# A change to a kernel

A Trainium2 kernel in raw Bass. Each change is traced through the code before it is run; then its result is given, and at the end why.

## The inputs

From the reference program:

~~~python
kernel_name = 'mk_flamingo_gated_d4_seqx_r8_4993b7'
~~~

The reference program's inputs, by name, type and shape:

~~~text
x: float32 [8, 128, 256]
ctx_2048: float32 [8, 128, 256]
mask_BxS2_bk0: bool [8, 128]
g_xattn: float32 [4]
g_ffn: float32 [4]
L0_xattn_Wq: float32 [256, 256]
L0_xattn_Wg: float32 [256, 256]
L0_xattn_bg: float32 [256]
L0_xattn_Wkv: float32 [512, 256]
L0_xattn_Wo: float32 [256, 256]
L0_ffn_Wr: float32 [256, 8]
L0_ffn_br: float32 [8]
L0_ffn_Wd: float32 [8, 256, 16]
L0_ffn_bd: float32 [8, 16]
L0_ffn_Wu: float32 [8, 16, 256]
L0_ffn_bu: float32 [8, 256]
L1_xattn_gamma: float32 []
L1_ffn_shared_w1: float32 [2, 256, 176]
L1_ffn_shared_b1: float32 [2, 176]
L1_ffn_shared_w2: float32 [2, 176, 256]
L1_ffn_shared_b2: float32 [2, 256]
L1_ffn_routed_w1: float32 [16, 256, 176]
L1_ffn_routed_b1: float32 [16, 176]
L1_ffn_routed_w2: float32 [16, 176, 256]
L1_ffn_routed_b2: float32 [16, 256]
L1_ffn_centroids: float32 [16, 256]
L1_ffn_bias: float32 [16]
L2_ffn_gate_w: float32 [704, 256]
L2_ffn_up_w: float32 [704, 256]
L2_ffn_down_w: float32 [256, 704]
L2_ffn_gate_s: float32 [704]
L2_ffn_up_s: float32 [704]
L2_ffn_down_s: float32 [256]
L3_xattn_w: float32 [256]
L3_xattn_u: float32 [256]
L3_ffn_router_w: float32 [8, 256]
L3_ffn_experts_down: float32 [8, 256, 16]
L3_ffn_experts_up: float32 [8, 16, 256]
~~~

## The kernel

This version passes the check below. Parts that the changes do not touch are left out, as marked.

~~~python
from contextlib import ExitStack
import numpy as np
import concourse.bass as bass
from concourse import mybir
ALU = mybir.AluOpType
ACT = mybir.ActivationFunctionType
F32 = mybir.dt.float32
F32R = mybir.dt.float32r
U8 = mybir.dt.uint8
AX_X = mybir.AxisListType.X
P = 128
NB = 8
D = 256
KC = D // P
G = 4
NG = NB // G
# ... lines 17 to 19 left out
class Machine:
    def __init__(self, nc, ctx, dram):
        self.nc, self.ctx, self.dram = nc, ctx, dram
        self.X = self.sb("X", [P, NB, D])
# ... lines 24 to 33 left out
        self.xn = self.sb("xn", [P, G, D])
        self.xn_all = self.sb("xn_all", [P, NB, D])
# ... lines 36 to 42 left out
        self.arena_f = self.sb("arena_f", [P, ARENA_F])
# ... lines 44 to 48 left out
        self.x_done = self.sem("x_done")
        self.x_in = [self.sem(f"x_in{g}") for g in range(NG)]
        self.vector_steps = self.sem("vector_steps")
        self.steps = 0
        self.norm_mv, self.norm_veps = self.sem("norm_mv"), self.sem("norm_veps")
        self.norm_rstd, self.norm_xn = self.sem("norm_rstd"), self.sem("norm_xn")
# ... lines 55 to 60 left out
    def step(self, instruction):
        instruction.then_inc(self.vector_steps, 1)
        self.steps += 1
    def wait_steps(self, dve):
        dve.wait_ge(self.vector_steps, self.steps)
# ... lines 66 to 91 left out
class Norm:
    def __init__(self, m, stage):
        self.m, self.stage = m, stage
        self.passed = stage * NG
        self.mv, self.veps, self.rstd, self.xn = m.norm_mv, m.norm_veps, m.norm_rstd, m.norm_xn
    def xn_at(self, n):
        return G * self.passed + n
# ... lines 99 to 101 left out
    def moments(self, dve, g):
        m = self.m
        for j in range(G):
            if self.stage:
                dve.wait_ge(m.x_done, m.x_at(self.stage - 1, G * g + j + 1))
            else:
                dve.wait_ge(m.x_in[g], 16)
            m.step(dve.bn_stats(m.stats[:, j, :], m.X[:, G * g + j, :]))
# ... lines 110 to 112 left out
    def scale(self, dve, g, out):
        m = self.m
        dve.wait_ge(self.rstd, self.passed + g + 1)
        for j in range(G):
            b = G * g + j
            dve.tensor_scalar(out(j), m.X[:, b, :], m.mv[:, j, 0:1], m.rstd[:, j:j + 1],
                              ALU.subtract, ALU.mult).then_inc(self.xn, 1)
    def gpsimd(self, pool, g):
        m = self.m
        pool.wait_ge(self.mv, self.xn_at(G * g + G))
        pool.tensor_scalar(m.veps[:, :], m.mv[:, :, 1], LN_EPS, None, ALU.add).then_inc(self.veps, 1)
        pool.wait_ge(self.veps, self.passed + g + 1)
        pool.tensor_tensor(m.rstd[:, :], m.veps[:, :], m.minus_half[:, 0:G], ALU.pow).then_inc(self.rstd, 1)
class Transposed:
    def __init__(self, m, banks, norm, hi=None, lo=None):
        self.m, self.banks, self.norm = m, banks, norm
# ... lines 129 to 135 left out
    def tensor(self, pe, g, xn):
        pe.wait_ge(self.norm.xn, self.norm.xn_at(G * g + G))
        for c in range(KC):
            for j in range(G):
                mm = pe.transpose(self.banks[g][c][:, j * P:(j + 1) * P], xn(j)[:, c * P:(c + 1) * P], self.m.ident)
# ... lines 141 to 167 left out
def l0_attention(m, stage):
    HD = 16
    s = lambda name: m.sem(f"l0a_{name}")
    norm = Norm(m, stage)
# ... lines 172 to 195 left out
    xn = [m.xn, m.work([P, G, D])]
# ... lines 197 to 210 left out
    out_bank = lambda j: m.bank[6 + j % 2][:, 0:D]
    def load(sp):
# ... lines 213 to 216 left out
        sp.dma_start(m.X[:, 0:G, :], x[:, 0:G, :]).then_inc(m.x_in[0], 16)
# ... lines 218 to 221 left out
        sp.dma_start(m.X[:, G:NB, :], x[:, G:NB, :]).then_inc(m.x_in[1], 16)
# ... lines 223 to 269 left out
    def vector(dve, next_moments, next_head):
# ... lines 271 to 274 left out
        def keys(g):
            for j in range(G):
# ... lines 277 to 279 left out
                dve.scalar_tensor_tensor(k_feat[:, j, :], kv_bank[j % 2][:, 0:D], 0.0, k_exp[:, j, :], ALU.max, ALU.add).then_inc(k_ready, 1)
        def queries(g):
# ... lines 282 to 286 left out
            for c in range(KC):
# ... lines 288 to 290 left out
                dve.scalar_tensor_tensor(q_feat[:, c, :], q_bank[c][:, :], 0.0, q_exp[:, c, :], ALU.max, ALU.add).then_inc(q_ready, 1)
            dve.wait_ge(bg_in, 16)
            for h in range(0, G, 2):
                dve.wait_ge(g_proj, G * g + h + 2)
                dve.tensor_tensor(g_sum[:, h:h + 2, :], m.bank[6 + h // 2][:, :].rearrange("p (j n) -> p j n", j=2),
                                  bg[:, :].unsqueeze(1).broadcast_to((P, 2, D)), ALU.add).then_inc(g_sum_ready, 1)
# ... lines 297 to 303 left out
        def attention(g):
            for j in range(G):
                dve.wait_ge(num_ready, G * g + j + 1)
                m.step(dve.tensor_scalar(z_den[:, j, :, :], num_bank(j)[:, :, P:P + 8], 1e-6, None, ALU.add))
# ... lines 308 to 315 left out
                dve.scalar_tensor_tensor(gated[:, j, :], g_tanh[:, j, :], 1.0, attn[:, j, :], ALU.add, ALU.mult).then_inc(gated_ready, 1)
        def outputs(g):
# ... lines 318 to 321 left out
            for j in range(G):
                dve.wait_ge(out_ready, G * g + j + 1)
                dve.scalar_tensor_tensor(m.X[:, G * g + j, :], out_bank(j), half_tg[:, 0:1], m.X[:, G * g + j, :],
                                         ALU.mult, ALU.add).then_inc(m.x_done, 1)
# ... lines 326 to 329 left out
        norm.vector(dve, 0, lambda j: xn[0][:, j, :])
# ... lines 331 to 334 left out
        for g in range(NG):
            queries(g)
            if g + 1 < NG:
                norm.vector(dve, g + 1, lambda j: xn[1][:, j, :])
# ... lines 339 to 343 left out
    def tensor(pe):
# ... lines 345 to 358 left out
        def queries(g):
            xt.tensor(pe, g, lambda j: xn[g][:, j, :])
# ... lines 361 to 365 left out
                mm.then_inc(q_proj, 1)
            after(pe, m.x_done, m.x_at(stage, G * g))
            for j in range(G):
                for c in range(KC):
                    mm = split_matmul(pe, g_bank(j), (m.xt_hi[:, c, j, :], m.xt_lo[:, c, j, :]), w("g", c), c == 0, c == KC - 1)
                mm.then_inc(g_proj, 1)
        def summaries(g):
            for j in range(G):
                pe.wait_ge(k_ready, G * g + (G if j < 2 else j + 1))
                pe.wait_ge(v_ready, G * g + (G if j < 2 else j + 1))
                if j >= 2:
                    pe.wait_ge(summary_ready, G * g + j - 1)
                for c in range(KC):
                    mm = pe.matmul(sum_bank(j)[:, c, 0:P + 1], k_feat[:, j, c * P:(c + 1) * P], v_one[:, j, c, :], start=True, stop=True)
                mm.then_inc(kv_sum, 1)
        def attention(g):
            pe.wait_ge(q_ready, KC * g + KC)
            for j in range(G):
                pe.wait_ge(summary_ready, G * g + j + 1)
                if j >= 2:
                    pe.wait_ge(attn_ready, G * g + j - 1)
                for c in range(KC):
                    mm = pe.matmul(num_bank(j)[:, c, 0:P + 8], q_feat[:, c, j * P:(j + 1) * P], summary[:, j, c, :], start=True, stop=True)
                mm.then_inc(num_ready, 1)
        def outputs(g):
            for j in range(G):
                pe.wait_ge(gated_ready, G * g + j + 1)
                if j >= 2:
                    pe.wait_ge(gt_lo_ready, G * g + j - 1)
                for c in range(KC):
                    mm = pe.transpose(gt_bank(j)[:, c, :], gated[:, j, c * P:(c + 1) * P], m.ident)
                mm.then_inc(gt_raw, 1)
            for j in range(G):
                pe.wait_ge(gt_lo_ready, G * g + j + 1)
                if j >= 2:
                    pe.wait_ge(m.x_done, m.x_at(stage, G * g + j - 1))
                for c in range(KC):
                    mm = split_matmul(pe, out_bank(j), (gt_hi[:, j, c, :], gt_lo[:, j, c, :]), w("o", c), c == 0, c == KC - 1)
                mm.then_inc(out_ready, 1)
        pe.wait_ge(w_lo_ready, 1)
        keys(0)
        pe.wait_ge(m.const_in, 32)
        for g in range(NG):
            queries(g)
            summaries(g)
            attention(g)
            if g + 1 < NG:
                keys(g + 1)
            outputs(g)
    return {"load": load, "gpsimd": gpsimd, "scalar": scalar, "vector": vector, "tensor": tensor}
def adapters(m, stage, name, first):
    E, R, K = 8, 16, 2
    BONUS = 3.0 * (1.0 - 1 / 625)
    ER = E * R
    s = lambda x: m.sem(f"{name}_{x}")
    gate = m.tg[:, 4:5] if first else m.tg[:, 7:8]
    norm = Norm(m, stage)
    xt = Transposed(m, [[m.bank[4], m.bank[5]], [m.bank[6], m.bank[7]]], norm,
                    lambda g, c: m.xt_hi[:, c, G * g:G * g + G, :], lambda g, c: m.xt_lo[:, c, G * g:G * g + G, :])
    W = m.sb(f"{name}_w", [P, KC, ER + E])
    W_hi = m.sb(f"{name}_w_hi", [P, KC, ER + E], F32R)
    W_lo = m.sb(f"{name}_w_lo", [P, KC, ER + E], F32R)
    up = m.sb(f"{name}_up", [P, D])
    if first:
        bias = m.sb(f"{name}_bias", [P, ER + E])
        up_bias = m.sb(f"{name}_up_bias", [E, D])
    per_group = lambda shape: [m.work(shape) for _ in range(NG)]
    xn = [m.xn, m.work([P, G, D])]
    proj = per_group([P, G, ER + E])
    logits = per_group([P, G, 2 * E])
    top = per_group([P, G, 8])
    chosen = per_group([P, G, 8])
    marked = per_group([P, G, 2 * E])
    mask = per_group([P, G, E])
    shifted = per_group([P, G, E])
    expd = per_group([P, G, E])
    kept = per_group([P, G, E])
    total = per_group([P, G])
    inv = per_group([P, G])
    weight = per_group([P, G, E])
# ... lines 446 to 452 stand in the diff
    hidden_ready = s("hidden")
    turned, turned_ready, out_ready = s("turned"), s("turned_copy"), s("out")
    proj_bank = lambda j: m.bank[j][:, 0:ER + E]
    turn_bank = lambda j: m.bank[6 + j % 2]
    out_bank = lambda j: m.bank[j][:, 0:D]
    LOADS = 4 if first else 2
    def load(sp):
        sp.dma_start(W[:, :, :], m.dram[f"{name}_w"].rearrange("p (c n) -> p c n", c=KC)).then_inc(loaded, 16)
        sp.dma_start(up[:, :], m.dram[f"{name}_up"]).then_inc(loaded, 16)
        if first:
            sp.dma_start(bias[:, :], m.dram[f"{name}_bias"].broadcast_to((P, ER + E))).then_inc(loaded, 16)
            sp.dma_start(up_bias[:, :], m.dram[f"{name}_up_bias"]).then_inc(loaded, 16)
    def gpsimd(pool):
        pool.wait_ge(loaded, 16 * LOADS)
        pool.tensor_copy(W_hi[:, :, :], W[:, :, :]).then_inc(w_parts, 1)
        pool.wait_ge(w_parts, 1)
        pool.tensor_tensor(W_lo[:, :, :], W[:, :, :], f(W_hi[:, :, :]), ALU.subtract).then_inc(w_parts, 1)
        norm.gpsimd(pool, 0)
        pool.wait_ge(m.x_done, m.x_at(stage, 0))
        for g in range(NG):
            pool.memset(logits[g][:, :, E:2 * E], -BIG).then_inc(pads, 1)
            pool.memset(chosen[g][:, :, :], -BIG).then_inc(pads, 1)
        norm.gpsimd(pool, 1)
    def scalar(act):
        def project(g):
            if not first:
                for j in range(G):
                    act.wait_ge(projected, G * g + j + 1)
                    act.activation(proj[g][:, j, :], proj_bank(j), ACT.Copy).then_inc(proj_ready, 1)
        def exponentials(g):
            act.wait_ge(shifted_ready, g + 1)
            act.activation(expd[g][:, :, :], shifted[g][:, :, :], ACT.Exp).then_inc(exp_ready, 1)
        def turn(g):
            for j in range(G):
                act.wait_ge(turned, G * g + j + 1)
                act.activation(hidden_t[g][:, j, :], turn_bank(j)[:, 0:P], ACT.Copy).then_inc(turned_ready, 1)
                if first:
                    act.activation(weight_t[g][:, j, :], turn_bank(j)[0:E, D:D + P], ACT.Copy).then_inc(turned_ready, 1)
        act.wait_ge(m.x_done, m.x_at(stage, 0))
        xt.scalar(act, 0)
        project(0)
        xt.scalar(act, 1)
        exponentials(0)
        project(1)
        turn(0)
        exponentials(1)
        turn(1)
    def head(dve):
        norm.scale(dve, 0, lambda j: xn[0][:, j, :])
    def vector(dve, next_moments, next_head):
        def project(g):
            if first:
                for j in range(G):
                    dve.wait_ge(projected, G * g + j + 1)
                    dve.tensor_tensor(proj[g][:, j, :], proj_bank(j), bias[:, :], ALU.add).then_inc(proj_ready, 1)
        def route(g):
            dve.wait_ge(proj_ready, G * g + G)
            dve.wait_ge(pads, 2 * NG)
            m.step(dve.tensor_scalar(logits[g][:, :, 0:E], proj[g][:, :, ER:ER + E], BONUS if first else 0.0, None, ALU.add))
            m.wait_steps(dve)
            for j in range(G):
                m.step(dve.max(top[g][:, j, :], logits[g][:, j, :]))
            m.wait_steps(dve)
            m.step(dve.tensor_copy(chosen[g][:, :, 0:K], top[g][:, :, 0:K]))
            dve.tensor_tensor(shifted[g][:, :, :], logits[g][:, :, 0:E], top[g][:, :, 0:1].broadcast_to((P, G, E)), ALU.subtract).then_inc(shifted_ready, 1)
            m.wait_steps(dve)
            for j in range(G):
                m.step(dve.match_replace(marked[g][:, j, :], chosen[g][:, j, :], logits[g][:, j, :], BIG))
            m.wait_steps(dve)
            m.step(dve.tensor_tensor(mask[g][:, :, :], marked[g][:, :, 0:E], logits[g][:, :, 0:E], ALU.not_equal))
            m.wait_steps(dve)
            dve.wait_ge(exp_ready, g + 1)
            m.step(dve.tensor_tensor(kept[g][:, :, :], expd[g][:, :, :], mask[g][:, :, :], ALU.mult))
            m.wait_steps(dve)
            m.step(dve.reduce_sum(total[g][:, :], kept[g][:, :, :], AX_X))
            m.wait_steps(dve)
            m.step(dve.reciprocal(inv[g][:, :], total[g][:, :]))
            m.wait_steps(dve)
            m.step(dve.tensor_tensor(weight[g][:, :, :], kept[g][:, :, :], inv[g][:, :].unsqueeze(2).broadcast_to((P, G, E)), ALU.mult))
            m.wait_steps(dve)
            for j in range(G):
                spread = weight[g][:, j, :].unsqueeze(2).broadcast_to((P, E, R))
                down = proj[g][:, j, 0:ER].rearrange("p (e r) -> p e r", e=E)
                into = hidden[g][:, j, :].rearrange("p (e r) -> p e r", e=E)
                if first:
                    dve.scalar_tensor_tensor(into, down, 0.0, spread, ALU.max, ALU.mult).then_inc(hidden_ready, 1)
                else:
                    dve.tensor_tensor(into, down, spread, ALU.mult).then_inc(hidden_ready, 1)
        def outputs(g):
# ... lines 542 to 558 stand in the diff
        route(1)
        outputs(0)
        next_moments(dve, 0)
        next_head(dve)
        outputs(1)
    def tensor(pe):
        def project(g):
            pe.wait_ge(xt.lo_ready, xt.lo_at(g + 1))
            for j in range(G):
                after(pe, proj_ready, G * (g - 1) + j + 1)
                for c in range(KC):
                    mm = split_matmul(pe, proj_bank(j), (m.xt_hi[:, c, G * g + j, :], m.xt_lo[:, c, G * g + j, :]), (W_hi[:, c, :], W_lo[:, c, :]), c == 0, c == KC - 1)
                mm.then_inc(projected, 1)
        def outputs(g):
            for j in range(G):
                pe.wait_ge(hidden_ready, G * g + j + 1)
                after(pe, turned_ready, (1 + first) * (G * g + j - 1))
                mm = pe.transpose(turn_bank(j)[:, 0:P], hidden[g][:, j, :], m.ident)
                if first:
                    mm = pe.transpose(turn_bank(j)[0:E, D:D + P], weight[g][:, j, :], m.ident)
                mm.then_inc(turned, 1)
            pe.wait_ge(proj_ready, NB)
            for j in range(G):
                pe.wait_ge(turned_ready, (1 + first) * (G * g + j + 1))
                if g:
                    pe.wait_ge(m.x_done, m.x_at(stage, G * (g - 1) + j + 1))
                mm = pe.matmul(out_bank(j), hidden_t[g][:, j, :], up[:, :], start=True, stop=not first)
                if first:
                    mm = pe.matmul(out_bank(j), weight_t[g][:, j, :], up_bias[:, :], start=False, stop=True)
                mm.then_inc(out_ready, 1)
        pe.wait_ge(w_parts, 2)
        pe.wait_ge(loaded, 16 * LOADS)
        pe.wait_ge(m.x_done, m.x_at(stage, 0))
        for g in range(NG):
            xt.tensor(pe, g, lambda j: xn[g][:, j, :])
            project(g)
        for g in range(NG):
            outputs(g)
    return {"load": load, "moments": norm.moments, "head": head, "gpsimd": gpsimd, "scalar": scalar, "vector": vector, "tensor": tensor}
def l1_attention(m, stage):
    H, HD, STACK = 8, 16, 48
    s = lambda x: m.sem(f"l1a_{x}")
    norm = Norm(m, stage)
    sel_raw = m.xn_all[:, :, :].rearrange("p b d -> p (b d)").rearrange("p (k q n) -> p k q n", k=4, q=4)
    sel = m.sb("l1a_sel", [P, 4, 4, P], F32R)
    gamma = m.sb("l1a_gamma", [P, 1])
    scale = m.work([P, 1])
    q_hi = m.xt_hi[:, :, :, :].rearrange("p c b n -> p (c b n)").rearrange("p (b d) -> p b d", b=NB)
    q_lo = m.xt_lo[:, :, :, :].rearrange("p c b n -> p (c b n)").rearrange("p (b d) -> p b d", b=NB)
    k_hi = [ring[:, 2 * D:3 * D] for ring in m.ring_hi]
    k_lo = [ring[:, 2 * D:3 * D] for ring in m.ring_lo]
    k_stack = [m.work([P, 4, D], F32R) for _ in range(2)]
    q_stack = [m.work([P, 4, D], F32R) for _ in range(2)]
    lower = [m.work([H, D], F32R) for _ in range(2)]
    v_hi = m.work([P, 2, KC, H, 2 * HD], F32R)
    v_lo = m.work([P, 2, KC, H, 2 * HD], F32R)
    maxima = [m.work([P, KC, H]) for _ in range(2)]
    PB = 3
    probs = m.work([P, PB, KC, D])
    by_chunk = lambda ring: ring[:, 0:2 * D].rearrange("p (k n) -> p k n", k=KC)
    p_hi = [by_chunk(m.ring_hi[0]), by_chunk(m.ring_hi[1]), m.work([P, KC, D], F32R)]
    p_lo = [by_chunk(m.ring_lo[0]), by_chunk(m.ring_lo[1]), m.work([P, KC, D], F32R)]
    o_raw = m.work([P, 2, D])
    o_hi = m.work([P, 2, D], F32R)
    o_lo = m.work([P, 2, D], F32R)
    out_sel_raw = m.work([P, 2, 2, P])
    out_sel = m.work([P, 2, 2, P], F32R)
    inv = m.work([P, D])
    ratio = m.work([P, D])
    sel_in, sel_ready = s("sel_in"), s("sel")
    k_hi_ready, k_split, v_ready, ones_ready, q_hi_ready, q_split = s("k_hi"), s("k_split"), s("v"), s("ones"), s("q_hi"), s("q_split")
    k_raw, q_raw, k_stacked, q_stacked = s("k_raw"), s("q_raw"), s("k_stacked"), s("q_stacked")
    scored, max_ready, max_turned, lower_ready, row_in = s("scored"), s("max"), s("max_turned"), s("lower"), s("row_in")
    lowered, exp_ready, p_split, summed = s("lowered"), s("exp"), s("p_split"), s("summed")
    out_sel_in, out_sel_ready, v_hi_ready = s("out_sel_in"), s("out_sel"), s("v_hi")
    taken, o_hi_ready, o_split, placed = s("taken"), s("o_hi"), s("o_split"), s("placed")
    k_bank, q_bank = [m.bank[2], m.bank[7]], [m.bank[3], m.bank[6]]
    LAG, LAG_V = 0, 3
    values = lambda b: m.CT[:, :, b, :].rearrange("p c (h d) -> p c h d", h=H)
    def load(sp):
        sp.dma_start(sel_raw[:, :, :, :], m.dram["l1a_sel"].rearrange("p (k q n) -> p k q n", k=4, q=4)).then_inc(sel_in, 16)
        sp.dma_start(gamma[:, :], m.dram["l1a_gamma"].broadcast_to((P, 1))).then_inc(sel_in, 16)
    def sync(sp):
        sp.wait_ge(m.x_done, m.x_at(stage, 0))
# ... lines 643 to 648 left out
    def gpsimd(pool):
# ... lines 650 to 652 left out
        pool.wait_ge(m.x_done, m.x_at(stage, 0))
        pool.wait_ge(m.const_in, 32)
        for part, one in ((v_hi, 1.0), (v_lo, 0.0)):
            rows = part[:, :, :, :, HD:2 * HD].rearrange("p n c h d -> p (n c h) d")
            pool.tensor_scalar(rows, m.minus_half[:, 0:1].unsqueeze(2).broadcast_to((P, 2 * KC * H, HD)), 0.0, one, ALU.mult, ALU.add).then_inc(ones_ready, 1)
        def low_parts(b):
# ... lines 659 to 661 left out
            pool.tensor_tensor(q_lo[:, b, :], m.xn_all[:, b, :], f(q_hi[:, b, :]), ALU.subtract).then_inc(q_split, 1)
# ... lines 663 to 680 left out
    def head(dve):
        dve.wait_ge(sel_ready, 1)
        norm.scale(dve, 0, lambda j: m.xn_all[:, j, :])
    def vector(dve, next_moments, next_head):
        norm.vector(dve, 1, lambda j: m.xn_all[:, G + j, :])
# ... lines 686 to 701 left out
        def take(b, pair):
            dve.wait_ge(summed, H * b + 2 * pair + 2)
# ... lines 704 to 706 left out
        def add(b):
# ... lines 708 to 712 left out
            dve.scalar_tensor_tensor(m.X[:, b, :], ratio[:, :], scale[:, 0:1], m.X[:, b, :], ALU.mult, ALU.add).then_inc(m.x_done, 1)
        for b in range(NB + 2):
# ... lines 715 to 727 left out
            if b >= 2:
                add(b - 2)
# ... lines 730 to 734 left out
    def scalar(act):
# ... lines 736 to 738 left out
        act.wait_ge(m.x_done, m.x_at(stage, 0))
        def high_parts(b):
            after(act, k_raw, 2 * (b - 1))
            act.activation(k_hi[b % 2], m.CN[:, b, :], ACT.Copy).then_inc(k_hi_ready, 1)
            act.wait_ge(norm.xn, norm.xn_at(b + 1))
            act.activation(q_hi[:, b, :], m.xn_all[:, b, :], ACT.Copy).then_inc(q_hi_ready, 1)
        def value_high_parts(b):
            after(act, summed, H * (b - 1))
# ... lines 747 to 752 left out
        def exps(b, heads):
            for h in heads:
                act.wait_ge(lowered, H * b + h + 1)
                after(act, summed, H * b + h + 1 - PB)
# ... lines 757 to 780 left out
    def tensor(pe):
        pe.wait_ge(sel_ready, 1)
        pe.wait_ge(m.x_done, m.x_at(stage, 0))
        pe.wait_ge(ones_ready, 2)
        def stacks(b, half):
            if b and half:
                pe.wait_ge(lower_ready, b)
                pe.wait_ge(m.x_done, m.x_at(stage, max(b - 2, 0)))
# ... lines 789 to 816 left out
        def products(b, h):
# ... lines 818 to 827 left out
            mm.then_inc(summed, 1)
        def place(b):
            pe.wait_ge(out_sel_ready, 1)
            pe.wait_ge(o_split, b + 1)
            pe.wait_ge(m.x_done, m.x_at(stage, b))
# ... lines 833 to 858 left out
def feed_forward(m, stage, name, chunks, experts):
# ... lines 860 to 862 left out
    norm = Norm(m, stage)
    xt = Transposed(m, [[m.bank[4], m.bank[5]], [m.bank[6], m.bank[7]]], norm,
                    lambda g, c: m.xt_hi[:, c, G * g:G * g + G, :], lambda g, c: m.xt_lo[:, c, G * g:G * g + G, :])
    gate = m.tg[:, 5:6] if experts else m.tg[:, 6:7]
    IN = 3 * P if experts else 4 * P
    COLS = IN + D
    LOADED = COLS + 1 if experts else COLS
# ... lines 870 to 874 left out
    summed = m.work([P, NB, D])
# ... lines 876 to 878 left out
    if experts:
# ... lines 880 to 909 left out
    side = lambda t: slice(G * t, G * t + G)
# ... lines 911 to 914 left out
    def load(sp):
        if experts:
# ... lines 917 to 920 left out
        else:
            sp.dma_start(scales[:, :, :], m.dram[f"{name}_scales"].rearrange("p (k n) -> p k n", k=2)).then_inc(cols_in, 16)
            sp.dma_start(out_scale[:, :], m.dram[f"{name}_out_scale"].broadcast_to((P, D))).then_inc(cols_in, 16)
    def sync(sp):
        sp.wait_ge(m.x_done, m.x_at(stage - 1, 0))
        def chunk(c, even_odd):
            after(sp, out_lo, c - 1)
            sp.dma_start(raw[even_odd][:, 0:LOADED], m.dram[f"{name}_w"][c, :, :]).then_inc(w_in[even_odd], 16)
        over_chunks(sp, chunks, chunk)
    def gpsimd(pool):
        norm.gpsimd(pool, 0)
        if experts:
            pool.wait_ge(cols_in, 48)
            for tile, h, l in ((cen[:, :, :], cen_hi[:, :, :], cen_lo[:, :, :]), (b2[:, :], b2_hi[:, :], b2_lo[:, :])):
                pool.tensor_copy(h, tile).then_inc(small_parts, 1)
            pool.wait_ge(small_parts, 2)
            for tile, h, l in ((cen[:, :, :], cen_hi[:, :, :], cen_lo[:, :, :]), (b2[:, :], b2_hi[:, :], b2_lo[:, :])):
                pool.tensor_tensor(l, tile, f(h), ALU.subtract).then_inc(small_parts, 1)
            pool.wait_ge(m.x_done, m.x_at(stage, 0))
            pool.memset(score[:, :, E:E + 8], -BIG).then_inc(pads, 1)
            pool.memset(chosen[:, :, :], -BIG).then_inc(pads, 1)
            pool.memset(gates[:, :, E:GE], 1.0).then_inc(pads, 1)
        norm.gpsimd(pool, 1)
        def low_in(c, n):
            pool.wait_ge(in_hi, c + 1)
            pool.tensor_tensor(lo[n][:, 0:IN], raw[n][:, 0:IN], f(hi[n][:, 0:IN]), ALU.subtract).then_inc(in_lo, 1)
        def chunk(c, n):
            if not is_last(c):
                low_in(c + 1, 1 - n)
            pool.wait_ge(out_hi, c + 1)
            pool.tensor_tensor(lo[n][:, IN:COLS], raw[n][:, IN:COLS], f(hi[n][:, IN:COLS]), ALU.subtract).then_inc(out_lo, 1)
        low_in(0, 0)
        over_chunks(pool, chunks, chunk)
    def scalar(act):
        def high_in(c, n):
            act.wait_ge(w_in[n], 8 * (c - n) + 16)
            after(act, h_raw, 2 * (c - 1))
            act.activation(hi[n][:, 0:IN], raw[n][:, 0:IN], ACT.Copy).then_inc(in_hi, 1)
        act.wait_ge(m.x_done, m.x_at(stage, 0))
        high_in(0, 0)
        for g in range(NG):
            xt.scalar(act, g)
        if experts:
            for g in range(NG):
                act.wait_ge(routed, g + 1)
                act.activation(th[:, side(g), :], m.bank[2 + g][:, 0:G * E].rearrange("p (j e) -> p j e", j=G), ACT.Tanh, scale=0.5).then_inc(th_ready, 1)
            for g in range(NG):
                act.wait_ge(turned, g + 1)
                act.activation(gates_t[:, side(g), :], wide(m.bank[2 + g])[0:2 * GE, :, :], ACT.Copy).then_inc(gates_t_ready, 1)
        def chunk(c, n):
            for t in range(2):
                act.wait_ge(h_raw, 2 * c + t + 1)
                after(act, gated_ready, 2 * (c - 1) + t + 1)
                if experts:
                    act.activation(hidden[:, side(t), :], wide(m.bank[t]), ACT.Relu, bias=raw[n][:, COLS:LOADED]).then_inc(h_ready, 1)
                else:
                    act.wait_ge(factors_ready, 1)
                    act.activation(hidden[:, side(t), :], wide(m.bank[t]), ACT.Tanh, scale=half[:, c:c + 1]).then_inc(h_ready, 1)
                    act.wait_ge(u_raw, 2 * c + t + 1)
                    act.activation(up[:, side(t), :], wide(m.bank[2 + t]), ACT.Copy, scale=factors[:, 1, c:c + 1]).then_inc(u_ready, 1)
            if not is_last(c):
                high_in(c + 1, 1 - n)
            after(act, used, c - 1)
            act.activation(hi[n][:, IN:COLS], raw[n][:, IN:COLS], ACT.Copy).then_inc(out_hi, 1)
            for t in range(2):
                act.wait_ge(gated_ready, 2 * c + t + 1)
                act.activation(h_hi[n][:, side(t), :], gated[:, side(t), :], ACT.Copy).then_inc(h_hi_ready, 1)
        over_chunks(act, chunks, chunk)
    def head(dve):
        norm.scale(dve, 0, lambda j: m.xn_all[:, j, :])
    def vector(dve, next_moments, next_head):
        dve.wait_ge(cols_in, 48 if experts else 32)
        if experts:
            m.step(dve.tensor_scalar(bias[:, :], bias[:, :], 0.5, None, ALU.add))
        else:
            m.step(dve.tensor_scalar(half[:, :], scales[:, 0, :], 0.5, None, ALU.mult))
            m.wait_steps(dve)
            dve.tensor_tensor(factors[:, 1, :], half[:, :], scales[:, 1, :], ALU.mult).then_inc(factors_ready, 1)
        norm.moments(dve, 1)
        xt.vector(dve, 0)
# ... lines 1001 to 1006 stand in the diff
            m.step(dve.scalar_tensor_tensor(score[:, :, 0:E], th[:, :, :], 0.5, bias[:, :].unsqueeze(1).broadcast_to((P, NB, E)), ALU.mult, ALU.add))
            m.wait_steps(dve)
            for b in range(NB):
                m.step(dve.max(top[:, b, :], score[:, b, :]))
            m.wait_steps(dve)
            m.step(dve.tensor_copy(chosen[:, :, 0:K], top[:, :, 0:K]))
            m.wait_steps(dve)
            for b in range(NB):
                m.step(dve.match_replace(marked[:, b, :], chosen[:, b, :], score[:, b, :], BIG))
            m.wait_steps(dve)
            m.step(dve.tensor_tensor(mask[:, :, :], marked[:, :, 0:E], score[:, :, 0:E], ALU.not_equal))
            m.wait_steps(dve)
            m.step(dve.tensor_tensor(kept[:, :, :], score[:, :, 0:E], mask[:, :, :], ALU.mult))
            m.wait_steps(dve)
            m.step(dve.reduce_sum(total[:, :], kept[:, :, :], AX_X))
            m.wait_steps(dve)
            m.step(dve.tensor_scalar(guarded[:, :], total[:, :], 1e-8, None, ALU.max))
            m.wait_steps(dve)
            m.step(dve.reciprocal(inv[:, :], guarded[:, :]))
            m.wait_steps(dve)
            m.step(dve.tensor_tensor(gates[:, :, 0:E], kept[:, :, :], inv[:, :].unsqueeze(2).broadcast_to((P, NB, E)), ALU.mult))
            m.wait_steps(dve)
            m.step(dve.tensor_copy(parts[:, :, 0, :], gates[:, :, :]))
            m.wait_steps(dve)
            dve.tensor_tensor(parts[:, :, 1, :], gates[:, :, :], f(parts[:, :, 0, :]), ALU.subtract).then_inc(gates_lo, 1)
        def chunk(c, n):
            for t in range(2):
                dve.wait_ge(h_ready, 2 * c + t + 1)
                after(dve, h_lo_ready, 2 * (c - 1) + t + 1)
                if experts:
                    dve.wait_ge(u_raw, 2 * c + t + 1)
                    dve.tensor_tensor(gated[:, side(t), :], wide(m.bank[2 + t]), hidden[:, side(t), :], ALU.mult).then_inc(gated_ready, 1)
                else:
                    dve.wait_ge(u_ready, 2 * c + t + 1)
                    m.step(dve.scalar_tensor_tensor(up[:, side(t), :], hidden[:, side(t), :], 1.0, up[:, side(t), :], ALU.add, ALU.mult))
                    m.wait_steps(dve)
                    dve.tensor_tensor(gated[:, side(t), :], wide(m.bank[t]), up[:, side(t), :], ALU.mult).then_inc(gated_ready, 1)
            for t in range(2):
                dve.wait_ge(h_hi_ready, 2 * c + t + 1)
                dve.tensor_tensor(h_lo[n][:, side(t), :], gated[:, side(t), :], f(h_hi[n][:, side(t), :]), ALU.subtract).then_inc(h_lo_ready, 1)
        over_chunks(dve, chunks, chunk)
        for q in range(NB // 2):
            if q == NB // 4:
# ... lines 1050 to 1061 stand in the diff
        if experts:
            pe.wait_ge(small_parts, 4)
        for g in range(NG):
            xt.tensor(pe, g, lambda j: m.xn_all[:, G * g + j, :])
            if experts:
                pe.wait_ge(xt.lo_ready, xt.lo_at(g + 1))
                for j in range(G):
                    for c in range(KC):
                        mm = split_matmul(pe, m.bank[2 + g][:, j * E:(j + 1) * E], (m.xt_hi[:, c, G * g + j, :], m.xt_lo[:, c, G * g + j, :]),
                                          (cen_hi[:, c, :], cen_lo[:, c, :]), c == 0, c == KC - 1)
                mm.then_inc(routed, 1)
        def gates_by_expert():
            pe.wait_ge(gates_lo, 1)
            for g in range(NG):
                for j in range(G):
                    mm = pe.transpose(m.bank[2 + g][0:2 * GE, j * P:(j + 1) * P], f(parts[:, G * g + j, :, :]).rearrange("p k e -> p (k e)"), m.ident)
                mm.then_inc(turned, 1)
            pe.wait_ge(gates_t_ready, NG)
            for b in range(NB):
                pe.matmul(acc(b), gates_t[:, b, :], b2_hi[:, :], start=b % 2 == 0, stop=False, skip_group_check=True)
                pe.matmul(acc(b), gates_t[:, b, :], b2_lo[:, :], start=False, stop=False, skip_group_check=True)
        def hidden_products(n, t, half):
            for k in range(KC):
                w = slice((KC * half + k) * P, (KC * half + k + 1) * P)
                mm = split_matmul(pe, m.bank[2 * half + t][:, :], (hi[n][:, w], lo[n][:, w]), (m.xt_hi[:, k, side(t), :], m.xt_lo[:, k, side(t), :]), k == 0, k == KC - 1)
            mm.then_inc(u_raw if half else h_raw, 1)
        def spread_gates(c, n, t):
            after(pe, gated_ready, 2 * (c - 1) + t + 1)
            pe.matmul(m.bank[2 + t][:, :], hi[n][0:2 * GE, KC * P:(KC + 1) * P], gates_t[:, side(t), :], start=True, stop=True).then_inc(u_raw, 1)
        def first_products(c, n):
            pe.wait_ge(in_lo, c + 1)
            for t in range(2):
                after(pe, h_ready if experts else gated_ready, 2 * (c - 1) + t + 1)
                hidden_products(n, t, 0)
                if not experts:
                    after(pe, u_ready, 2 * (c - 1) + t + 1)
                    hidden_products(n, t, 1)
                elif not is_first(c):
                    spread_gates(c, n, t)
            if experts and is_first(c):
                gates_by_expert()
                for t in range(2):
                    spread_gates(c, n, t)
        def second_products(c, n):
            pe.wait_ge(out_lo, c + 1)
            for b in range(NB):
                if b % G == 0:
                    pe.wait_ge(h_lo_ready, 2 * c + b // G + 1)
                for part, (x, w) in enumerate(((h_lo, hi), (h_hi, lo), (h_hi, hi))):
                    start = not experts and is_first(c) and part == 0 and b % 2 == 0
                    mm = pe.matmul(acc(b), x[n][:, b, :], w[n][:, IN:COLS], start=start, stop=is_last(c) and part == 2, skip_group_check=True)
                if is_last(c) and b % 2:
                    mm.then_inc(used, 1)
            if not is_last(c):
                mm.then_inc(used, 1)
        def chunk(c, n):
            first_products(c, n)
            if not is_first(c):
                second_products(c - 1, 1 - n)
        pe.wait_ge(xt.lo_ready, xt.lo_at(NG))
        over_chunks(pe, chunks, chunk)
        second_products(chunks - 1, (chunks - 1) % 2)
    return {"load": load, "moments": norm.moments, "head": head, "sync": sync, "gpsimd": gpsimd, "scalar": scalar, "vector": vector, "tensor": tensor}
def l2_attention(m, stage):
    NEG = -1e30
    s = lambda x: m.sem(f"l2a_{x}")
    norm = Norm(m, stage)
    mask_raw = m.sb("l2a_mask_raw", [P, NB, P], U8)
    mask = m.work([P, NB, P])
    below = m.work([P, NB, P])
    valid = m.sb("l2a_valid", [P, NB])
    valid_tg = m.sb("l2a_valid_tg", [P, NB])
    per_group = lambda shape: [m.work(shape) for _ in range(NG)]
    xn = [m.xn, m.work([P, G, D])]
    xt = per_group([P, KC, G, P])
    kept = per_group([P, G, P])
    masked = per_group([P, G, P])
    top = per_group([P, G])
    neg_top = per_group([P, G])
    expd = per_group([P, G, P])
    total = per_group([P, G])
    inv = per_group([P, G])
    weight = per_group([P, G])
    probs_t = per_group([P, G, P])
# ... lines 1146 to 1151 left out
    def gpsimd(pool):
# ... lines 1153 to 1155 left out
        pool.tensor_scalar(below[:, :, :], mask[:, :, :], -1.0, -NEG, ALU.add, ALU.mult).then_inc(mask_ready, 1)
    def scalar(act):
        act.wait_ge(m.x_done, m.x_at(stage, 0))
# ... lines 1159 to 1170 left out
    def head(dve):
        norm.scale(dve, 0, lambda j: xn[0][:, j, :])
    def vector(dve, next_moments, next_head):
        norm.vector(dve, 1, lambda j: xn[1][:, j, :])
# ... lines 1175 to 1178 left out
        for g in range(NG):
# ... lines 1180 to 1183 left out
            m.step(dve.tensor_tensor(masked[g][:, :, :], kept[g][:, :, :], below[:, G * g:G * g + G, :], ALU.add))
# ... lines 1185 to 1188 left out
        for g in range(NG):
# ... lines 1190 to 1198 left out
            for j in range(G):
                b = G * g + j
                dve.wait_ge(out_ready, b + 1)
                dve.scalar_tensor_tensor(m.X[:, b, :], m.bank[4 + j][:, 0:D], weight[g][:, j:j + 1], m.X[:, b, :], ALU.mult, ALU.add).then_inc(m.x_done, 1)
    def tensor(pe):
        pe.wait_ge(m.ctx_in, 16)
        pe.wait_ge(m.cn_in, 16)
        pe.wait_ge(m.x_done, m.x_at(stage, 0))
        for g in range(NG):
            pe.wait_ge(norm.xn, norm.xn_at(G * g + G))
            after(pe, xt_ready, KC * g)
            for c in range(KC):
                for j in range(G):
                    mm = pe.transpose(m.bank[c][:, j * P:(j + 1) * P], xn[g][:, j, c * P:(c + 1) * P], m.ident)
# ... lines 1213 to 1219 left out
        for g in range(NG):
# ... lines 1221 to 1226 left out
            for j in range(G):
                if g:
                    pe.wait_ge(m.x_done, m.x_at(stage, G * (g - 1) + j + 1))
                pe.matmul(m.bank[4 + j][:, 0:D], probs_t[g][:, j, :], m.CN[:, G * g + j, :], start=True, stop=True).then_inc(out_ready, 1)
    return {"load": load, "moments": norm.moments, "head": head, "gpsimd": gpsimd, "scalar": scalar, "vector": vector, "tensor": tensor}
def l3_attention(m, stage):
# ... lines 1233 to 1235 left out
    norm = Norm(m, stage)
# ... lines 1237 to 1258 left out
    def gpsimd(pool):
        norm.gpsimd(pool, 0)
        pool.wait_ge(m.x_done, m.x_at(stage, 0))
# ... lines 1262 to 1280 left out
        def back(n):
# ... lines 1282 to 1284 left out
            pool.tensor_tensor(here(fade, n), here(fade, n), of(lead, n), ALU.add).then_inc(pool_terms, 1)
# ... lines 1286 to 1292 left out
    def scalar(act):
        act.wait_ge(m.x_done, m.x_at(stage, 0))
# ... lines 1295 to 1307 left out
    def head(dve):
        norm.scale(dve, 0, lambda j: m.xn_all[:, j, :])
    def vector(dve, next_moments, next_head):
        norm.vector(dve, 1, lambda j: m.xn_all[:, G + j, :])
        dve.wait_ge(decay_ready, KC)
        dve.wait_ge(wu_in, 16)
        def front(n):
            w, u = wu[:, n % KC, 0:1], wu[:, n % KC, 1:2]
            dve.wait_ge(k_ready, n + 1)
            m.step(dve.tensor_tensor_scan(row(o, n), row(decay, n), row(k, n), NEG, ALU.add, ALU.max))
            m.wait_steps(dve)
            dve.scalar_tensor_tensor(here(fade, n), past(o, n), w, here(o, n), ALU.add, ALU.subtract).then_inc(diffs, 1)
            dve.scalar_tensor_tensor(of(lead, n), here(k, n), u, past(o, n), ALU.add, ALU.max).then_inc(diffs, 1)
            dve.wait_ge(diffs, 3 * n + 2)
            dve.scalar_tensor_tensor(of(e, n), here(k, n), u, of(lead, n), ALU.add, ALU.subtract).then_inc(diffs, 1)
        def back(n):
            dve.wait_ge(exps, 4 * n + 2)
            m.step(dve.tensor_tensor_scan(row(q_sum, n), row(fade, n), row(enter, n), 0.0, ALU.mult, ALU.add))
            dve.wait_ge(entered_ready, n + 1)
            dve.wait_ge(exps, 4 * n + 4)
            dve.tensor_tensor_scan(row(p_sum, n), row(fade, n), row(entered, n), 0.0, ALU.mult, ALU.add).then_inc(p_ready, 1)
# ... lines 1329 to 1332 left out
            m.step(dve.tensor_tensor(den, den, of(e, n), ALU.add))
# ... lines 1334 to 1340 left out
            if n % KC == 0 and n:
                add(n // KC - 1)
        def add(g):
            for q in range(G // 2 * g, G // 2 * (g + 1)):
                dve.wait_ge(turned, q + 1)
                dve.scalar_tensor_tensor(m.X[:, 2 * q:2 * q + 2, :], m.bank[4 + q][:, :].rearrange("p (j n) -> p j n", j=2), m.tg[:, 3:4],
                                         m.X[:, 2 * q:2 * q + 2, :], ALU.mult, ALU.add).then_inc(m.x_done, 2)
        in_turn(front, back)
        next_head(dve)
        add(NG - 1)
    def tensor(pe):
        pe.wait_ge(m.x_done, m.x_at(stage, 0))
        for g in range(NG):
            pe.wait_ge(norm.xn, norm.xn_at(G * g + G))
            for c in range(KC):
                for j in range(G):
                    mm = pe.transpose(m.bank[2 * g + c][:, j * P:(j + 1) * P], m.xn_all[:, G * g + j, c * P:(c + 1) * P], m.ident)
# ... lines 1358 to 1365 left out
def program(nc, dram, out):
    with ExitStack() as ctx:
# ... lines 1368 to 1385 left out
        def _(sp):
# ... lines 1387 to 1392 left out
            for g in range(NG):
                sp.wait_ge(m.x_done, m.x_at(len(stages) - 1, G * g + G))
                sp.dma_start(y[:, G * g:G * g + G, :], m.X[:, G * g:G * g + G, :]).then_inc(stored, 16)
# ... lines 1396 to 1464 left out
def swiglu_chunks(a):
    gate, up, down = (np.asarray(a[f"L2_ffn_{n}_w"]) for n in ("gate", "up", "down"))
    chunks = -(-gate.shape[0] // P)
    first = [padded(w, chunks * P, 0).reshape(chunks, P, KC, P).transpose(0, 3, 2, 1).reshape(chunks, P, KC * P) for w in (gate, up)]
    second = padded(down, chunks * P, 1).T.reshape(chunks, P, D)
    scales = np.stack([padded(a[f"L2_ffn_{n}_s"], chunks * P, 0).reshape(chunks, P).T for n in ("gate", "up")], axis=1)
    return np.concatenate(first + [second], axis=2), scales.reshape(P, -1)
# ... lines 1472 to 1513 left out
~~~

## The check

Each version is built for the chip and then run in the instruction-level simulator with its race detector on. The run must end, and the outputs must be finite and agree with the reference within bounds. A version can fail by a data race, a semaphore race, a deadlock, NaN or inf, wrong values, a read of memory that it has not written, or a refusal by the build. The simulator fills memory that was never written with NaN and refuses most reads of bytes that still belong to an earlier tile.

## Change 1, to the kernel above

~~~diff
--- before.py
+++ after.py
@@ -446,7 +446,6 @@
     hidden = per_group([P, G, ER])
     hidden_t = per_group([P, G, P])
     weight_t = per_group([E, G, P])
-    plus_x = per_group([P, G, D])
     loaded, w_parts, pads = s("loaded"), s("w_parts"), s("pads")
     projected, proj_ready = s("projected"), s("proj")
     shifted_ready, exp_ready = s("shifted"), s("exp")
@@ -542,17 +541,16 @@
             for j in range(G):
                 b = G * g + j
                 dve.wait_ge(out_ready, b + 1)
-                if first:
-                    dve.scalar_tensor_tensor(m.X[:, b, :], out_bank(j), gate, m.X[:, b, :], ALU.mult, ALU.add).then_inc(m.x_done, 1)
-                else:
-                    m.step(dve.tensor_tensor(plus_x[g][:, j, :], out_bank(j), xn[g][:, j, :], ALU.add))
-                    m.wait_steps(dve)
-                    dve.scalar_tensor_tensor(m.X[:, b, :], plus_x[g][:, j, :], gate, m.X[:, b, :], ALU.mult, ALU.add).then_inc(m.x_done, 1)
+                dve.scalar_tensor_tensor(m.X[:, b, :], out_bank(j), gate, m.X[:, b, :], ALU.mult, ALU.add).then_inc(m.x_done, 1)
         norm.moments(dve, 1)
         xt.vector(dve, 0)
         norm.scale(dve, 1, lambda j: xn[1][:, j, :])
         dve.wait_ge(loaded, 16 * LOADS)
         project(0)
+        if not first:
+            dve.wait_ge(norm.xn, norm.xn_at(NB))
+            for b in range(NB):
+                m.step(dve.scalar_tensor_tensor(m.X[:, b, :], xn[b // G][:, b % G, :], gate, m.X[:, b, :], ALU.mult, ALU.add))
         xt.vector(dve, 1)
         route(0)
         project(1)
@@ -1001,6 +999,10 @@
         norm.scale(dve, 1, lambda j: m.xn_all[:, G + j, :])
         xt.vector(dve, 1)
         if experts:
+            dve.wait_ge(norm.xn, norm.xn_at(NB))
+            for q in range(NB // 2):
+                two = slice(2 * q, 2 * q + 2)
+                m.step(dve.scalar_tensor_tensor(m.X[:, two, :], m.xn_all[:, two, :], gate, m.X[:, two, :], ALU.mult, ALU.add))
             dve.wait_ge(th_ready, NG)
             m.wait_steps(dve)
             dve.wait_ge(pads, 3)
@@ -1050,12 +1052,11 @@
                 next_moments(dve, 0)
             dve.wait_ge(used, chunks + q)
             two = m.bank[4 + q][:, :].rearrange("p (j n) -> p j n", j=2)
-            if experts:
-                m.step(dve.tensor_tensor(summed[:, 2 * q:2 * q + 2, :], two, m.xn_all[:, 2 * q:2 * q + 2, :], ALU.add))
-            else:
+            if not experts:
                 m.step(dve.tensor_tensor(summed[:, 2 * q:2 * q + 2, :], two, out_scale[:, :].unsqueeze(1).broadcast_to((P, 2, D)), ALU.mult))
-            m.wait_steps(dve)
-            dve.scalar_tensor_tensor(m.X[:, 2 * q:2 * q + 2, :], summed[:, 2 * q:2 * q + 2, :], gate, m.X[:, 2 * q:2 * q + 2, :], ALU.mult, ALU.add).then_inc(m.x_done, 2)
+                m.wait_steps(dve)
+                two = summed[:, 2 * q:2 * q + 2, :]
+            dve.scalar_tensor_tensor(m.X[:, 2 * q:2 * q + 2, :], two, gate, m.X[:, 2 * q:2 * q + 2, :], ALU.mult, ALU.add).then_inc(m.x_done, 2)
         next_head(dve)
     def tensor(pe):
         pe.wait_ge(m.x_done, m.x_at(stage, 0))
~~~

### Trace

1. The diff, hunk by hunk.
 - Adapters, allocation: `plus_x = per_group([P, G, D])` goes (two arena tiles of 4 KiB per partition).
 - Adapters, `outputs(g)`: one `scalar_tensor_tensor` from `out_bank(j)` (banks 0 to 3) into `m.X[:, b, :]`, incrementing `x_done`, now serves both values of `first`. A step and a `wait_steps` go.
 - Adapters, `vector`, only when not `first`: a wait on `norm.xn`, then eight steps updating `m.X[:, b, :]` from `xn[b // G]`.
 - `feed_forward`, experts only: a wait on `norm.xn`, then four steps updating `m.X[:, two, :]` from `m.xn_all`.
 - `feed_forward`, output loop: experts read bank 4+q straight into `m.X`; the other form keeps `summed`, its step and its wait, under `two`.

2. Arithmetic. The old adapter computed X + gate*(out + xn). The new one computes (X + gate*xn) + gate*out, with the same `gate` column. The experts form changes in the same way. For the non-experts form, `two` is rebound to `summed[...]` after the scaling, giving X + gate*(acc*out_scale) as before. Only fp32 rounding differs. No term is lost or counted twice: b runs 0 to 7 once, and q covers pairs (0,1), (2,3), (4,5), (6,7).

3. Does the early update spoil the normalisation, which also reads X? In the adapter, the DVE order is `norm.moments(dve, 1)`, `xt.vector(dve, 0)`, `norm.scale(dve, 1, ...)`, then the update. `scale` reads `m.X[:, b, :]` and increments `self.xn` on completion. The Trainium skill's Vector page warns that the DRAIN does not make a same-engine read-after-write safe, and the update reads the `xn` that `scale` writes, so a real wait or an explicit drain is needed. The added `dve.wait_ge(norm.xn, norm.xn_at(NB))` has the value G*passed + 8 = 4*(2*stage) + 8 = 8*stage + 8. Each stage gives eight increments, four from `head` and four from `scale(1)`, so all of this stage's scales must have finished. The `bn_stats` reads feed mv, then Pool's veps and rstd, and `scale` waits on rstd, so they are finished as well. The same wait covers the writes of `xn[0]` and `xn[1]`. Closed for the adapter.

4. The same question in `feed_forward`: `norm.scale(dve, 1, lambda j: m.xn_all[:, G + j, :])` and `xt.vector(dve, 1)` precede the added block, and `head` has written `m.xn_all` blocks 0 to 3. The wait value is again 8*stage + 8. The write of X follows the last normalisation read, and all eight blocks of `xn_all` are complete. PE also reads `xn_all` for its transposes, but two reads do not conflict.

5. Can the new X write overtake the previous stage's X write? For group 1, `moments` waits `m.x_at(self.stage - 1, G * g + j + 1)`, that is, blocks 5 to 8 of the previous stage. Group 0's moments waited for blocks 1 to 4 before `head`. Both come earlier in the DVE stream than the update, so all eight previous updates have landed.

6. Can another stage or the store see a half-updated X? Next-stage moments wait on this stage's `x_done`, which only the final instruction increments. The output DMA waits `m.x_at(len(stages) - 1, G * g + G)`. The new steps increment `vector_steps`, never `x_done`, and precede every final update in DVE order. No consumer is released early.

7. Is the final read of X ordered after the early write on the same engine? In the adapter, `route(0)` issues its logits step and then `m.wait_steps(dve)`, whose target is the running total and therefore includes all eight new steps. It precedes `outputs(0)`; `outputs(1)` is later. In experts, the block is followed by `dve.wait_ge(th_ready, NG)` and `m.wait_steps(dve)`, which include the four new steps, far ahead of q=0. Closed on both paths.

8. Do the removed waits order anything else? For experts, the output loop's `wait_steps` covered the `summed` step, now gone. The last earlier steps, including `parts[:, :, 0, :]`, are waited before `gates_lo` is incremented. The expert `chunk` issues no step, so nothing is outstanding at q=0. At q=2, `next_moments(dve, 0)` reads X group 0 after waiting on `x_done`, and the q=0 and q=1 finals increment it by 2 each, 4 in all. In the adapter, `route(1)` ends its steps with a wait before `hidden`, and `outputs` reads nothing from a step except X. The lines after `bn_stats` in `moments` are left out, and the diff does not alter them.

9. PSUM lifetime. Adapter PE reuses `out_bank(j)` for g=1 after `x_done` reaches `x_at(stage, j + 1)`. That increment now sits on the instruction that reads the bank, so its completion is exactly the bank's release. For a middle trip, j=2 at g=1 waits for block 3 of this stage, whose read was of bank 2. The expert read waits `used` at `chunks + q`: chunks-1 increments from non-last chunks plus q+1 from the last. For q=0 and q=3 that gives chunks and chunks+3, matching. The next stage's PE waits for this stage's `x_done` before its first write.

10. Operand legality. In the adapter and the experts form the final instruction has one PSUM tensor input and one SBUF tensor input; the Vector engine's limit of one PSUM tensor input is kept. The output is fp32 SBUF. `two` is [P, 2, D] on both sides. In the early update, both tensors and the [P, 1] `gate` start at partition 0, so the quadrant hazard does not arise. Input and output name identical elements in place, with no shifted overlap.

11. `gate` is now read earlier. The writer of `m.tg` and the DVE wait on it are left out. The printed `outputs` of stage-1 adapters, with `tg[:, 4:5]`, has no wait of its own, and `half_tg` is used in l0. Whether one wait covers columns 5 and 7 is not shown. Both new reads nevertheless occur after whole stages of DVE work, and no printed line writes these columns later.

12. Could the added waits deadlock? They depend only on DVE instructions already issued, whose `rstd` comes from Pool. Pool's path to `norm.gpsimd(pool, 1)` needs loads, the previous stage's `x_done` and `mv`, none of which follows the new block. `vector_steps` has only DVE increments, and each wait asks for the full total, so no subset can satisfy it. Its counts are unchanged: minus eight plus eight in the adapter, minus four plus four in experts.

13. Removing `plus_x`, the adapter's last listed work tile, moves no other tile of that stage and adds no space. No reader of it remains. `summed` is still allocated, and in the experts form is neither written nor read.

14. Weighing. The riskiest access is the early in-place write of X, between the normalisation reads and the final update. It is closed before by the wait on `norm.xn` at 8*stage + 8 and after by `wait_steps` in `route(0)` and after `th_ready`. The residue is the unseen wait on `m.tg` and a small rounding change ahead of the last routing. The forecast is that the version passes.

Verdict before the run: it passes the check (chance of passing: 93 in 100).

### Result

The version passed the check.

## Why change 1 passed

A near version failed with a data race:

~~~text
RaceCondition: Single-core race (core 0)
READ(arena_f) without proper synchronization with prior op WRITE(arena_f) which is DVE instruction #760, but this READ is only synchronized with DVE instructions through #757.
Prior Instruction I-2783 : DVE TensorScalarPtr wait:S[norm_rstd]>=16 out=[dt.float32@arena_f_set:[[19000, 128], [1, 256]]] in=[dt.float32@X_set+1024:[[2048, 128], [1, 256]], dt.float32@mv_set:[[8, 128], [1, 1]], dt.float32@rstd_set:[[4, 128], [1, 1]]] op0=AluOpType.subtract reverse0=False op1=AluOpType.mult reverse1=False apply_transpose=False is_tensor_scalar_addr=False is_scalar_tensor_tensor=False is_tensor_tensor_scan=False negate_second_output=False  update:S[norm_xn]++1
[cut]
~~~

From that version to this one:

~~~diff
--- before.py
+++ after.py
@@ -447,5 +447,4 @@
     hidden_t = per_group([P, G, P])
     weight_t = per_group([E, G, P])
-    plus_x = per_group([P, G, D])
     loaded, w_parts, pads = s("loaded"), s("w_parts"), s("pads")
     projected, proj_ready = s("projected"), s("proj")
@@ -550,4 +549,5 @@
         project(0)
         if not first:
+            dve.wait_ge(norm.xn, norm.xn_at(NB))
             for b in range(NB):
                 m.step(dve.scalar_tensor_tensor(m.X[:, b, :], xn[b // G][:, b % G, :], gate, m.X[:, b, :], ALU.mult, ALU.add))
@@ -1000,4 +1000,5 @@
         xt.vector(dve, 1)
         if experts:
+            dve.wait_ge(norm.xn, norm.xn_at(NB))
             for q in range(NB // 2):
                 two = slice(2 * q, 2 * q + 2)
~~~

The easiest place to break is the new adapter update, which reads `xn[b // G][:, b % G, :]` on the Vector engine that has just written it in `norm.scale(dve, 1, lambda j: xn[1][:, j, :])`. The line that keeps it right is `dve.wait_ge(norm.xn, norm.xn_at(NB))`. Its value is 8*stage + 8, so it needs all eight scale increments of the stage.

The near version lacks that wait. The message's writer waits `norm_rstd>=16`; with `self.passed + g + 1` and `passed = stage * NG` this is stage 7, g=1. Its input `X_set+1024` is block 4, and its output lies in `arena_f`, so it is DVE #760 writing `xn[1][:, 0, :]`. The reader is ordered only through #757. Its text is cut, but it is the added update at b=4: that is the Vector read of `xn[1][:, 0, :]` behind the wait that the repair adds to the adapter. The other adapter line of the repair only drops the `plus_x` allocation. The experts block lacked the same wait, but it reads `xn_all`, so this message is not about it.

The deciding rule comes from the message: issue order on the Vector engine does not count as synchronization. The Vector page agrees that a same-engine read-after-write needs a semaphore, but it also measured that one intervening DVE op removes the stale read. Here seven DVE instructions stand between each group-1 write and its update read, so harm on a chip is unlikely (not run).

After the update, `m.wait_steps(dve)` in `route(0)` and after `th_ready` orders the final in-place update of X.

The trace in hindsight. The forecast was right. Step 3 decided it: it refused to rely on Vector program order, computed the wait as 8*stage + 8 and noted that it covers the writes of `xn[0]` and `xn[1]`. Step 4 did the same for `xn_all`, and step 7 closed the later side.

Step 3 is false in "four from `head`" for each stage: `l0_attention` returns no `head` and calls `norm.vector(dve, 0, ...)`. The body of `norm.vector` is left out, so eight per stage rests on it for the attention stages. The pass supports that total.

Step 11 rested on left-out lines for the writer of `m.tg` and the DVE wait on it, and guessed the stage number of the first adapters. The pass settles the `gate` doubt for the simulator only.

To carry over. When an update is moved up close to the same Vector engine's write of its input, check for a semaphore wait whose value includes that write's last increment, and for another wait before the next in-place use of the result.
